# A change to a kernel

A Trainium2 kernel in raw Bass. Each change is traced through the code before it is run; then its result is given, and at the end why.

## The inputs

The reference program's inputs, by name, type and shape:

~~~text
L0_attn_x: float32 [2, 1024, 128]
L0_attn_ln_l_g: float32 [128]
L0_attn_ln_l_b: float32 [128]
L0_attn_ln_g_g: float32 [128]
L0_attn_ln_g_b: float32 [128]
L0_attn_wl_in: float32 [384, 128]
L0_attn_bl_in: float32 [384]
L0_attn_wl_out: float32 [128, 128]
L0_attn_bl_out: float32 [128]
L0_attn_wg_in: float32 [384, 128]
L0_attn_bg_in: float32 [384]
L0_attn_wg_out: float32 [128, 128]
L0_attn_bg_out: float32 [128]
L0_ffn_index_b: int32 [256]
L0_ffn_index_t: int32 [256]
L0_ffn_sw1: float32 [64, 128]
L0_ffn_sb1: float32 [64]
L0_ffn_sw2: float32 [64, 128]
L0_ffn_sb2: float32 [64]
L0_ffn_sw3: float32 [128, 64]
L0_ffn_sb3: float32 [128]
L0_ffn_s_ln_g: float32 [64]
L0_ffn_s_ln_b: float32 [64]
L0_ffn_sg_w: float32 [1, 128]
L0_ffn_sg_b: float32 [1]
L0_ffn_eg_w: float32 [8, 128]
L0_ffn_eg_b: float32 [8]
L0_ffn_exp_bias: float32 [8]
L0_ffn_ew1: float32 [8, 64, 128]
L0_ffn_eb1: float32 [8, 64]
L0_ffn_ew2: float32 [8, 64, 128]
L0_ffn_eb2: float32 [8, 64]
L0_ffn_ew3: float32 [8, 128, 64]
L0_ffn_eb3: float32 [8, 128]
L0_ffn_sel_ln_g: float32 [64]
L0_ffn_sel_ln_b: float32 [64]
L1_attn_w_q: float32 [16, 64, 128]
L1_attn_w_k: float32 [16, 64, 128]
L1_attn_w_v: float32 [16, 64, 128]
L1_attn_w_o: float32 [128, 1024]
L1_ffn_gate_w: float32 [128, 8]
L1_ffn_w1: float32 [8, 128, 512]
L1_ffn_b1: float32 [8, 512]
L1_ffn_w2: float32 [8, 512, 128]
L1_ffn_b2: float32 [8, 128]
L2_attn_ln_w: float32 [2, 128]
L2_attn_ln_b: float32 [2, 128]
L2_attn_Wk: float32 [2, 128, 128]
L2_attn_Wv: float32 [2, 128, 128]
L2_attn_Wr: float32 [2, 128, 128]
L2_attn_Wo: float32 [2, 128, 128]
L2_ffn_wg1: float32 [128, 32]
L2_ffn_bg1: float32 [32]
L2_ffn_wg2: float32 [32, 8]
L2_ffn_w_in: float32 [8, 128, 256]
L2_ffn_w_out: float32 [8, 256, 128]
L3_attn_Wq: float32 [16, 128, 8]
L3_attn_Wk: float32 [16, 128, 8]
L3_attn_Wv: float32 [16, 128, 8]
L3_attn_gn_weight: float32 [128]
L3_attn_gn_bias: float32 [128]
L3_attn_Wout: float32 [128, 128]
L3_ffn_Wg: float32 [128, 8]
L3_ffn_W1: float32 [8, 128, 256]
L3_ffn_b1: float32 [8, 256]
L3_ffn_W2: float32 [8, 256, 128]
L3_ffn_b2: float32 [8, 128]
~~~

## The kernel

This version passes the check below. Parts that the changes do not touch are left out, as marked.

~~~python
from contextlib import ExitStack
import concourse.bass as bass
from concourse import mybir
F32 = mybir.dt.float32
I32 = mybir.dt.int32
BF16 = mybir.dt.bfloat16
ALU = mybir.AluOpType
ACT = mybir.ActivationFunctionType
AX = mybir.AxisListType
P = 128
D = 128
B = 2
T = 1024
NT = B * T // P
TB = T // P
GT = 4
NG = NT // GT
GW = GT * P
NE = 8
EPS = 1e-5
class Steps:
    def __init__(self, eng, sem):
        self.eng, self.sem, self.base, self.k, self.turn, self.per = eng, sem, 0, 0, None, 0
    def done(self, ins):
        ins.then_inc(self.sem, 1)
        self.k += 1
        at = self.base + self.k
        self.eng.wait_ge(self.sem, at if self.turn is None else self.turn * self.per + at)
    def loop(self, turn, per, first=0):
# ... lines 30 to 33 left out
class Core:
    def __init__(self, nc, ctx):
        self.nc, self.ctx, self.shared = nc, ctx, {}
        self.x = self.sb("x", [P, NT, D])
        self.xn = self.sb("xn", [P, NT, D])
        self.xnT = self.sb("xnT", [P, NT * P])
        self.acc = self.sb("acc", [P, NT, D])
        self.ident = self.sb("ident", [P, P])
        self.stat = self.sb("stat", [P, NT, 6])
        self.small = self.sb("small", [P, 24, NT])
# ... lines 44 to 50 stand in the diff
        self.arena = self.sb("arena", [P, 19840])
        h, glowT, route = carve(self.arena, (2, GW), (NT * P,), (6, NT * NE))
        self.moe_h, self.glowT = h, glowT[0:32, :]
# ... lines 54 to 57 left out
    def sb(self, name, shape, dt=F32):
        return self.ctx.enter_context(self.nc.sbuf_tensor(name, shape, dt))
# ... lines 60 to 62 left out
        sem, start = self.shared[name]
# ... lines 64 to 67 left out
    def sem(self, name):
        return self.ctx.enter_context(self.nc.semaphore(name))
def carve(area, *shapes):
    at, out = 0, []
    for shape in shapes:
        n = 1
        for s in shape:
            n *= s
        v = area[:, at:at + n]
        if len(shape) == 2:
            v = v.rearrange("p (a b) -> p a b", b=shape[1])
        elif len(shape) == 3:
            v = v.rearrange("p (a b c) -> p a b c", b=shape[1], c=shape[2])
        out.append(v)
        at += n
    assert at <= area.shape[1], at
    return out
# ... lines 85 to 87 left out
    for _ in range(3):
# ... lines 89 to 91 left out
def token_stats(dve, k, g):
    stat, x = k.stat.rearrange("p t c -> p (t c)"), k.x.rearrange("p t d -> p (t d)")
    for j in range(GT):
        ins = dve.bn_stats(stat[:, bass.ds(g * (GT * 6) + j * 6, 6)], x[:, bass.ds(g * GW + j * D, D)])
    k.stats_given = True
    return ins
def row_stats(dve, st, src, stat, n, width, sm, inner=False, given=False):
# ... lines 99 to 102 left out
    mean, rstd, d, v, t, v2, r2 = (sm[:, k, 0:n] for k in range(7))
# ... lines 104 to 113 left out
    rsqrt(dve, st, v2, rstd, t)
    if inner:
        st.done(dve.tensor_tensor(d, rstd, rstd, ALU.mult))
# ... lines 117 to 119 left out
        st.done(dve.tensor_tensor(rstd, rstd, r2, ALU.mult))
    return mean, rstd
class Signal:
    def __init__(self, sem, start):
        self.sem, self.start = sem, start
    def at(self, n):
        return self.start + n
class Norm:
    def __init__(self, k, n):
# ... lines 129 to 142 stand in the diff
        st.done(ins)
def norm_tensor(pe, k, s):
    for g in range(NG):
        pe.wait_ge(s.rows.sem, s.rows.at(g + 1))
        if g >= 2:
            pe.wait_ge(s.ready.sem, s.ready.at(g - 1))
        for j in range(GT):
            ins = pe.transpose(k.ps[:, 6 + g % 2, j * P:(j + 1) * P], k.xn[:, g * GT + j, :], k.ident[:, :])
        ins.then_inc(s.turned.sem, 1)
def norm_scalar(act, k, s, scale=None, bias=None):
    for g in range(NG):
        act.wait_ge(s.turned.sem, s.turned.at(g + 1))
        dst, src = k.xnT[:, g * GW:(g + 1) * GW], k.ps[:, 6 + g % 2, :]
        if scale is None:
            ins = act.activation(dst, src, ACT.Copy)
        else:
            ins = act.activation(dst, src, ACT.Identity, bias=bias, scale=scale)
# ... lines 160 to 162 left out
        self.norm = Norm(k, n)
        self.nf, self.func, self.w, self.gate = nf, func, w, gate
# ... lines 165 to 171 left out
        self.hidden = k.counted("moe_hidden", NG * NE * nf)
        self.y_mm = k.counted("moe_y_mm", NG * NE * nf)
        self.y_used = k.counted("moe_y_used", NG * NE)
def moe_tensor(pe, k, s):
# ... lines 176 to 178 left out
    if s.gate == "gelu":
        for g in range(NG):
            pe.wait_ge(s.norm.ready.sem, s.norm.ready.at(g + 1))
# ... lines 182 to 184 left out
    pe.wait_ge(s.norm.ready.sem, s.norm.ready.at(NG))
# ... lines 186 to 188 left out
        ins = pe.matmul(k.ps[:, 4, t * NE:(t + 1) * NE], lhs, rhs, start=True, stop=True)
    ins.then_inc(s.logits.sem, 1)
    nf, S = s.nf, NE * s.nf
    with pe.Fori(0, NG) as g:
        def hidden(i):
            pe.wait_ge(s.hidden.sem, s.hidden.at(g * S + i + 1))
            e, f = divmod(i, nf)
            pe.matmul(k.ps[:, i % 2, :], w.w1[:, e, f * P:(f + 1) * P], k.xnT[:, bass.ts(g, GW)],
                      start=True, stop=True).then_inc(s.hidden_mm.sem, 1)
        hidden(0)
        for i in range(S):
# ... lines 200 to 202 left out
            pe.wait_ge(s.hidden.sem, s.hidden.at(g * S + i + 3))
# ... lines 204 to 210 left out
def moe_scalar(act, k, s):
    w = s.w
    act.wait_ge(w.loaded, w.loads)
    if s.hidden.start == 0:
        act.sem_inc(s.hidden.sem, 2)
# ... lines 216 to 223 left out
    S = NE * s.nf
    with act.Fori(0, NG) as g:
        for i in range(S):
# ... lines 227 to 229 left out
            act.activation(w.h[:, i % 2, :], k.ps[:, i % 2, :], s.func, **kw).then_inc(s.hidden.sem, 1)
def moe_vector(dve, st, k, s):
# ... lines 232 to 237 left out
    R = k.route
    lg = k.ps[:, 4, 0:NT * NE].rearrange("p (t e) -> p t e", e=NE)
    m1, m2, i1, tot = (k.small[:, 8 + q, :] for q in range(4))
    def wide(v):
        return v.unsqueeze(2).broadcast_to([P, NT, NE])
# ... lines 243 to 250 left out
    dve.tensor_tensor(R[:, 4], R[:, 0], wide(m1), ALU.subtract).then_inc(s.gap.sem, 1)
# ... lines 252 to 258 left out
    dve.tensor_tensor(k.comb[:, :, :], R[:, 2], wide(tot), ALU.mult).then_inc(s.routed.sem, 1)
# ... lines 260 to 262 left out
    S = NE * s.nf
    with dve.Fori(0, NG) as g:
        st.loop(g, NE * (w.b2 is not None) + 2)
        for e in range(NE):
            dve.wait_ge(s.y_used.sem, s.y_used.at(g * NE + e + 2))
            if w.b2 is not None:
                for j in range(GT):
                    acc, gate = k.acc[:, bass.ds(g * GT + j, 1), :], k.comb[:, bass.ds(g * GT + j, 1), e]
# ... lines 271 to 287 left out
class Causal:
    HEADS, DH = 16, 64
# ... lines 290 to 295 left out
        self.norm, self.w = Norm(k, n), w
# ... lines 297 to 323 left out
def causal_pool(pool, k, s):
    w = s.w
    pool.wait_ge(w.loaded, w.loads)
    pool.wait_ge(s.norm.rows.sem, s.norm.rows.at(1))
# ... lines 328 to 336 left out
def causal_tensor(pe, k, s):
    w, U = s.w, s.U
    norm_tensor(pe, k, s.norm)
    pe.wait_ge(s.norm.ready.sem, s.norm.ready.at(NG))
    def project(what, g, pair, b, bank):
        at = b * T + g * GW
# ... lines 343 to 350 left out
    def scores(f, b, u):
# ... lines 352 to 357 left out
        for i, qt, _, width in s.spans(u):
            for c in range(0, width, GW):
                n = min(GW, width - c)
                for h in range(2):
                    rows = slice(64 * h, 64 * h + 64)
# ... lines 363 to 372 left out
        for i, (_, kt, m, at) in enumerate(s.quads(u)):
# ... lines 374 to 381 left out
    def values(f, b, qts, first=False):
# ... lines 383 to 398 left out
    def output(n, pair):
        pe.wait_ge(s.o_out, n + 1)
        pe.wait_ge(s.wo_slice, pair + 1)
        for j in range(GT):
            for h in range(2):
                rows = slice(64 * h, 64 * h + 64)
# ... lines 405 to 408 left out
    def pair(p, first=False, last=False):
# ... lines 410 to 460 left out
    pair(0, first=True)
# ... lines 462 to 466 left out
def causal_scalar(act, k, s):
# ... lines 468 to 473 left out
    def exp(f, b, u, first=False):
        for h in range(2):
# ... lines 476 to 478 left out
            src = k.ps[:, 2 * h:2 * h + 2, :].rearrange("p a b -> p (a b)")
# ... lines 480 to 484 left out
        for i, (qt, a, m, _) in enumerate(s.quads(u)):
# ... lines 486 to 495 left out
    def pair(p, first=False, last=False):
# ... lines 497 to 517 left out
    pair(0, first=True)
# ... lines 519 to 522 left out
def causal_vector(dve, st, k, s):
    U = s.U
    norm_vector(dve, st, k, s.norm)
    def kv_copy(what, f, b, g, bank):
# ... lines 527 to 529 left out
        else:
            tiles = b * TB + g * GT
            ins = dve.tensor_copy(s.v[:, tiles:tiles + GT, :], k.ps[:, bank, :].rearrange("p (j d) -> p j d", d=P))
        ins.then_inc(s.kv_out, 1)
    def negmax(f, u):
        for h in range(2):
            dve.wait_ge(s.scores, 2 * (f * U + u) + (h + 1))
            src = k.ps[:, 2 * h:2 * h + 2, :].rearrange("p a b -> p (a b)")
# ... lines 538 to 541 left out
        for i, (qt, a, m, _) in enumerate(s.quads(u)):
# ... lines 543 to 557 left out
    def pair(p, first=False, last=False):
# ... lines 559 to 577 left out
    pair(0, first=True)
# ... lines 579 to 587 left out
        ins = token_stats(dve, k, g)
# ... lines 589 to 592 left out
        self.norm = Norm(k, n)
# ... lines 594 to 641 left out
    norm_vector(dve, st, k, None, dst=s.h)
    st.done(dve.memset(s.decay[:, :], s.DECAY))
    for i in range(s.LAYERS):
        norm_vector(dve, st, k, s.norms[i], src=s.h)
# ... lines 646 to 668 left out
class Retention:
    DH = 8
    CHUNKS = NT // B
    def __init__(self, k, n, w):
        self.norm, self.w = Norm(k, n), w
# ... lines 674 to 693 left out
        (self.qm, self.kT, self.qd, self.v, self.kd, self.oT, self.vm, self.S, self.KV, self.gr, self.gs) = carve(
            k.arena, (4, NT * P), (NT * P,), (NT * P,), (NT, P), (NT, P), (NT * P,), (2, 544), (P,), (P,),
            (NG * 6,), (10, B))
# ... lines 697 to 701 left out
def retention_pool(pool, k, s):
    pool.wait_ge(s.norm.ready.sem, s.norm.ready.at(NG))
    pool.memset(s.vm[:, :, :], 0.0).then_inc(s.cleared, 1)
def retention_tensor(pe, k, s):
# ... lines 706 to 708 left out
    for g in range(NG):
        bank, cols = 4 * (g % 2), slice(g * GW, (g + 1) * GW)
        pe.wait_ge(s.norm.ready.sem, s.norm.ready.at(NG if g >= 1 else 1))
# ... lines 712 to 719 left out
        for at, rhs in ((bank + 2, w.wk), (bank + 3, w.wv)):
# ... lines 721 to 725 left out
    def scores(n):
        pe.wait_ge(s.masked, 4 * (n // GT + 1))
        for half in range(2):
# ... lines 729 to 733 left out
            for j in range(2):
                rows = slice(64 * half + 32 * j, 64 * half + 32 * j + 32)
                pe.matmul(k.ps[:, 2 * (i % 3) + j, :], s.kT[rows, n * P:(n + 1) * P],
                          s.qm[rows, :, n * P:(n + 1) * P], start=True, stop=True,
                          tile_position=(rows.start, 0)).then_inc(s.scores, 1)
# ... lines 739 to 772 left out
def retention_scalar(act, k, s):
# ... lines 774 to 776 left out
    for g in range(NG):
        act.wait_ge(s.qd_out, g + 1)
        for m in range(4):
            act.activation(s.qm[:, m, g * GW:(g + 1) * GW], s.qd[:, g * GW:(g + 1) * GW], ACT.Copy,
                           scale=w.rows[:, m:m + 1]).then_inc(s.masked, 1)
    def spread(n):
# ... lines 783 to 786 left out
        dst = s.vm[:, n % 2, :].rearrange("p (m x) -> p m x", x=P + 8)[:, :, 0:P]
# ... lines 788 to 796 left out
def retention_vector(dve, st, k, s):
# ... lines 798 to 800 left out
    def tiles(v):
        return v.rearrange("p (j d) -> p j d", d=P)
    def every(v, n):
        return v[:, :].unsqueeze(1).broadcast_to([P, n, P])
    for g in range(NG):
# ... lines 806 to 816 left out
        dve.tensor_copy(s.v[:, g * GT:(g + 1) * GT, :], tiles(k.ps[:, bank + 3, :])).then_inc(s.kv_out, 1)
# ... lines 818 to 842 left out
    G = s.gs
    parts = s.gr.rearrange("p (b g o c) -> p b (g o) c", b=B, o=2, c=3)
    mean, var, dm = G[:, 0, :], G[:, 1, :], G[:, 2, :]
    d4 = s.KV[:, 0:4 * B].rearrange("p (b c) -> p b c", c=4)
    st.done(dve.tensor_reduce(dm, parts[:, :, :, 1], AX.X, ALU.add))
    dve.tensor_scalar(mean, dm, 0.25, None, ALU.mult).then_inc(s.sums, 1)
# ... lines 849 to 866 left out
    for b in range(B):
        o = s.oT[:, b * T:(b + 1) * T]
        dve.tensor_scalar(o, o, G[:, 8, b:b + 1], G[:, 9, b:b + 1], ALU.mult, ALU.add).then_inc(s.normed, 1)
    for g in range(NG):
        dve.wait_ge(s.y_mm, g + 1)
        x = k.x[:, g * GT:(g + 1) * GT, :]
        dve.tensor_tensor(x, k.ps[:, g, :].rearrange("p (j d) -> p j d", d=D), x, ALU.add)\
            .then_inc(s.y_used, 1)
        dve.wait_ge(s.y_used, g + 1)
        ins = token_stats(dve, k, g)
    st.done(ins)
# ... lines 878 to 883 stand in the diff
        self.u_mm = k.counted("l0_u_mm", NG)
        self.u_out = k.counted("l0_u_out", NG)
        self.gathered = k.counted("l0_gathered", 1)
# ... lines 887 to 895 left out
        self.sig = k.counted("l0_sig", 3)
        self.pre = k.counted("l0_pre", 1)
        self.e_mm = k.counted("l0_e_mm", 1)
        self.e_out = k.counted("l0_e_out", 1)
        self.scattered = k.counted("l0_scattered", 2)
# ... lines 901 to 909 stand in the diff
    for q in range(NE // 2):
        ins = pe.matmul(k.ps[0:NE, 1, 0:D], w.bsel[:, q, :], w.ew3[:, q, :], start=(q == 0), stop=(q == NE // 2 - 1))
    ins.then_inc(w.prep_mm, 1)
def prepare_vector(dve, st, k, w):
    dve.wait_ge(w.loaded, w.loads)
    st.done(dve.memset(w.sb_rows[:, :], 1.0))
    st.done(dve.tensor_scalar(w.sb_rows[:, :], w.sb_rows[:, :], w.ln[:, 1:2], None, ALU.mult))
    st.done(dve.tensor_scalar(w.bsel[:, :, :], w.bmask[:, :, :], w.ln[:, 3:4], None, ALU.mult))
# ... lines 918 to 935 stand in the diff
    for m in range(s.MT):
        pool.iota(s.hotT[:, m, :], pattern=[[1, NT * P]], base=0, channel_multiplier=0,
                  allow_small_or_imprecise_dtypes=True).then_inc(s.onehot.sem, 1)
        pool.wait_ge(s.onehot.sem, s.onehot.at(NT + 2 * m + 1))
        pool.tensor_scalar(s.hotT[:, m, :], s.hotT[:, m, :], w.numberc[:, m:m + 1], None, ALU.is_equal)\
            .then_inc(s.onehot.sem, 1)
def l0moe_tensor(pe, k, s):
    w = s.w
    norm_tensor(pe, k, s.norm)
    if s.first:
        prepare_tensor(pe, k, w)
        pe.wait_ge(w.prep, 2)
    for g in range(NG):
        pe.wait_ge(s.norm.ready.sem, s.norm.ready.at(g + 1))
        for j in range(GT):
            t = g * GT + j
            ins = pe.matmul(k.ps[:, g, j * P:(j + 1) * P], k.xnT[:, t * P:(t + 1) * P], w.sw12[:, :],
                            start=True, stop=True)
        ins.then_inc(s.u_mm.sem, 1)
    pe.wait_ge(s.norm.rows.sem, s.norm.rows.at(NG))
    for t in range(NT):
        pe.wait_ge(s.onehot.sem, s.onehot.at(t + 1))
        ins = pe.matmul(k.ps[:, 4, 0:s.M], k.xn[:, t, :], s.hot[:, t, :], start=(t == 0), stop=(t == NT - 1))
# ... lines 959 to 966 left out
        ins = pe.matmul(k.ps[:, 5, m * 9:m * 9 + 9], s.xmT[:, m * P:(m + 1) * P], w.score[:, :],
                        start=True, stop=True)
    ins.then_inc(s.m_mm.sem, 1)
    def turn(src, n):
        for q in range(2):
            for j in range(4):
                i = 4 * q + j
                ins = pe.transpose(k.ps[:, 6 + q, j * P:(j + 1) * P],
                                   src[:, 2 * i:2 * i + 2, :].rearrange("p a b -> p (a b)"), k.ident[:, :])
            ins.then_inc(s.zT_ps.sem, 1)
    pe.wait_ge(s.z.sem, s.z.at(1))
    pe.wait_ge(s.norm.ready.sem, s.norm.ready.at(NG))
    turn(s.z_sb, 0)
    pe.wait_ge(s.zT.sem, s.zT.at(2))
    pe.wait_ge(s.m_out.sem, s.m_out.at(1))
    for q in range(2):
        for t in range(8 * q, 8 * q + 8):
            j = t % 8 // 2
            rows = slice(64 * (t % 2), 64 * (t % 2) + 64)
            ins = pe.matmul(k.ps[:, 2 * (t % 2) + q, j * P:(j + 1) * P], s.zTs[rows, (t // 2) * P:(t // 2 + 1) * P],
                            w.sw3g[rows, :], start=True, stop=True)
        ins.then_inc(s.s_mm.sem, 1)
# ... lines 989 to 995 stand in the diff
    for m in range(s.MT):
        for q in range(NE // 2):
            pe.matmul(k.ps[:, 5, m * P:(m + 1) * P], s.zTs[:, (4 * m + q) * P:(4 * m + q + 1) * P],
                      w.ew3g[:, q, :], start=(q == 0), stop=False)
        ins = pe.matmul(k.ps[:, 5, m * P:(m + 1) * P], s.cT[0:NE, m * P:(m + 1) * P], w.B3[:, :],
# ... lines 1001 to 1004 left out
    pe.wait_ge(s.onehot.sem, s.onehot.at(NT + 2 * s.MT))
    for t in range(NT):
        for m in range(s.MT):
            ins = pe.matmul(k.ps[:, t // 2, 256 * (t % 2):256 * (t % 2) + P + 2],
                            s.hotT[:, m, t * P:(t + 1) * P], s.scat[:, m, :],
                            start=(m == 0), stop=(m == s.MT - 1))
        if t % (NT // 2) == NT // 2 - 1:
            ins.then_inc(s.scattered.sem, 1)
def l0moe_scalar(act, k, s):
    norm_scalar(act, k, s.norm)
    act.wait_ge(s.u_out.sem, s.u_out.at(NG))
    act.activation(s.s[:, :, :], s.u[:, :, 0:s.H], ACT.Silu).then_inc(s.silu.sem, 1)
    act.wait_ge(s.gathered.sem, s.gathered.at(1))
    act.activation(s.xmT, k.ps[:, 4, 0:s.M], ACT.Copy).then_inc(s.xm.sem, 1)
    act.wait_ge(s.m_out.sem, s.m_out.at(1))
    act.activation(s.rt[:, 1, :], s.rt[:, 0, :], ACT.Sigmoid).then_inc(s.sig.sem, 1)
    act.wait_ge(s.z.sem, s.z.at(1))
    act.activation(s.s[:, :, :], s.um[:, :, 0:s.H], ACT.Silu).then_inc(s.silu.sem, 1)
# ... lines 1023 to 1026 left out
    act.activation(s.mix[:, 2, :], s.mix[:, 1, :], ACT.Exp).then_inc(s.sig.sem, 1)
    act.activation(s.mix[:, 3, :], s.mix[:, 1, :], ACT.Exp, scale=-1.0).then_inc(s.sig.sem, 1)
    act.wait_ge(s.s_mm.sem, s.s_mm.at(2))
    for q in range(2):
        act.wait_ge(s.zT_ps.sem, s.zT_ps.at(q + 3))
        act.activation(s.zTs[:, q * 512:(q + 1) * 512], k.ps[:, 6 + q, :], ACT.Copy).then_inc(s.zT.sem, 1)
    act.wait_ge(s.zT_ps.sem, s.zT_ps.at(5))
# ... lines 1034 to 1056 stand in the diff
        dve.tensor_tensor(s.um[:, 8 * m:8 * m + 8, :].rearrange("p a b -> p (a b)"),
                          k.ps[:, 2 * m:2 * m + 2, :].rearrange("p a b -> p (a b)"), w.eb12[:, :], ALU.add)
    dve.tensor_tensor(s.rt[:, 0, :].rearrange("p (m e) -> p m e", e=9),
                      k.ps[:, 5, 0:18].rearrange("p (m e) -> p m e", e=9),
                      w.score_b[:, :].unsqueeze(1).broadcast_to([P, s.MT, 9]), ALU.add).then_inc(s.m_out.sem, 1)
    MT, R = s.MT, s.rt
    dve.wait_ge(s.sig.sem, s.sig.at(1))
    def by_e(row, lo=0, n=NE):
        return R[:, row, :].rearrange("p (m e) -> p m e", e=9)[:, :, lo:lo + n]
    def wide(v, n=NE):
        return v.unsqueeze(2).broadcast_to([P, MT, n])
    best, diff, ea, eb, w0, w1 = (s.mix[:, i, :] for i in range(6))
    st.done(dve.tensor_tensor(by_e(2), by_e(1, 1), w.exp_b[:, :].unsqueeze(1).broadcast_to([P, MT, NE]), ALU.add))
    st.done(dve.tensor_reduce(best, by_e(2), AX.X, ALU.max))
    st.done(dve.tensor_tensor(by_e(3), by_e(2), wide(best), ALU.is_equal))
    st.done(dve.scalar_tensor_tensor(by_e(3), by_e(3), -float(NE), k.iota8[:, 0:MT, :], ALU.mult, ALU.add))
    st.done(dve.tensor_reduce(best, by_e(3), AX.X, ALU.min))
    st.done(dve.tensor_tensor(by_e(4), by_e(3), wide(best), ALU.is_equal))
    st.done(dve.tensor_tensor(by_e(5), by_e(4), by_e(1, 1), ALU.mult))
# ... lines 1076 to 1092 stand in the diff
            dve.tensor_tensor(s.so[:, 8 * q + odd:8 * q + 8:2, :],
                              k.ps[:, 2 * odd + q, :].rearrange("p (j d) -> p j d", d=P),
                              w.b3[:, :].unsqueeze(1).broadcast_to([P, GT, P]), ALU.add).then_inc(s.s_out.sem, 1)
    dve.tensor_scalar(s.scat[:, :, P], w0, -1.0, None, ALU.add)
    dve.memset(s.scat[:, :, P + 1], 1.0)
    dve.wait_ge(s.e_mm.sem, s.e_mm.at(1))
    dve.tensor_copy(s.scat[:, :, 0:P], k.ps[:, 5, 0:s.M].rearrange("p (m d) -> p m d", d=P)).then_inc(s.e_out.sem, 1)
    cols = k.ps[:, :, :].rearrange("p a (b c) -> p a b c", c=256)
    for half in range(2):
        tiles, banks = slice(half * (NT // 2), (half + 1) * (NT // 2)), slice(4 * half, 4 * half + 4)
        wsum, count, f, r = (s.tot[:, i, tiles] for i in range(4))
# ... lines 1104 to 1108 left out
        st.done(dve.reciprocal(r, count))
# ... lines 1110 to 1124 left out
class Full:
    HEADS, DH = 16, 8
    ROWS = 9 * DH
    MAX_ROW = 96
    QH = T // GW
    RING, SLOTS, PHASES = 3, 4, HEADS * B
    TURNS = PHASES // SLOTS
    MAXIMA = TB * QH
    STEP = MAXIMA + 1
    LOADS, MAX_LOADS = 2 * 3 + 1, 3
    def __init__(self, k, n, w):
        self.norm, self.w, self.n = Norm(k, n), w, n
# ... lines 1137 to 1144 left out
        self.zeroed = k.sem(f"{n}_zeroed")
# ... lines 1146 to 1165 left out
        self.biased = k.sem(f"{n}_biased")
# ... lines 1167 to 1171 left out
        self.stack = stacks.bitcast(BF16).rearrange("p (s c n) -> p s c n", s=self.SLOTS, c=2)
# ... lines 1173 to 1182 left out
    def item(self, t, q, i, alone=False):
        at = (4 if not alone else 0) if i is None else i + (i >= 4 and q != -2)
        if t is None:
            number = at + (self.MAXIMA if q == -1 else 0)
            return number, number % self.RING, number - self.RING + 1
        place = self.STEP * q + at
        number = t * (self.STEP * self.SLOTS) + (self.MAXIMA + self.STEP + place)
        return number, place % self.RING, number - (1 if place < 2 else self.RING - 1)
def full_sync(sp, k, s):
    def store(b):
        for c in range(2):
            sp.wait_ge(s.parts, 2 * b + c + 1)
            sp.dma_start(s.dram[c][:, :, b * T:(b + 1) * T].rearrange("i p n -> p i n"),
                         s.split[:, c, :, b * T:(b + 1) * T]).then_inc(s.stored[b], 16)
    def load(slot, head, b):
        sp.dma_start(s.stack[s.MAX_ROW:s.MAX_ROW + 3, slot, 0, :], s.stack[s.MAX_ROW + 3:s.MAX_ROW + 6, slot, 0, :])\
            .then_inc(s.stacked[slot], 16)
        for i in range(3):
            rows = s.stack[3 * i * s.DH:3 * (i + 1) * s.DH, slot, :, :]
            channels = s.dram[0][i, bass.ds(head * s.DH, s.DH), b * T:(b + 1) * T]
            sp.dma_start(rows[:, 0, :], channels.unsqueeze(0).broadcast_to([3, s.DH, T])).then_inc(s.stacked[slot], 16)
            sp.dma_start(rows[:, 1, :], s.dram[1][:, bass.ds(head * s.DH, s.DH), b * T:(b + 1) * T])\
                .then_inc(s.stacked[slot], 16)
    def max_rows(n, slot):
        sp.wait_ge(s.max_parts, n + 1)
# ... lines 1208 to 1210 left out
    def turn(t, last=False):
        for q in range(s.SLOTS):
            if not (last and q == s.SLOTS - 1):
                max_rows(t * s.SLOTS + (q + 1), (q + 1) % s.SLOTS)
            if not last:
                sp.wait_ge(s.scores, t * (s.SLOTS * TB) + (q + 1) * TB)
                load(q, (t + 1) * (s.SLOTS // B) + q // B, q % B)
    for b in range(B):
        store(b)
        sp.wait_ge(s.stored[b], 16 * 2)
        if b == 0:
            sp.wait_ge(s.zeroed, 1)
# ... lines 1223 to 1225 left out
    max_rows(0, 0)
    with sp.Fori(0, s.TURNS - 1) as t:
        turn(t)
# ... lines 1229 to 1241 stand in the diff
    pool.wait_ge(s.zeroed, 2)
    own = Steps(pool, s.pool_steps)
    lap = 16 * (s.LOADS + s.MAX_LOADS)
# ... lines 1245 to 1250 left out
    def max_parts(n, number, place):
        a, b, c = (s.nmT[0:TB, place, i, :] for i in range(3))
        full, r, zero = s.nmf[0:TB, :], s.nmr[0:TB, :], k.zeros[0:TB, 0:P]
        pool.wait_ge(s.ring_free, number + 1)
        own.done(pool.tensor_tensor(a, full, zero, ALU.add))
        own.done(pool.tensor_tensor(r, full, a, ALU.subtract))
        own.done(pool.tensor_tensor(b, r, zero, ALU.add))
        pool.tensor_tensor(c, r, b, ALU.subtract).then_inc(s.max_parts, 1)
        pool.wait_ge(s.max_parts, n + 1)
    def divide(n, head, b):
        pool.wait_ge(s.divisor, n + 1)
        pool.tensor_tensor(s.acc[:, b * TB:(b + 1) * TB, bass.ds(head * s.DH, s.DH)], s.sums[:, :, 0:s.DH],
                           s.rsum[:, :].unsqueeze(2).broadcast_to([P, TB, s.DH]), ALU.mult).then_inc(s.normalized, 1)
        pool.wait_ge(s.normalized, n + 1)
    def turn(t, first=False, last=False):
        for q in range(s.SLOTS):
# ... lines 1267 to 1269 left out
            if not (last and q == s.SLOTS - 1):
                if q == 0 and not first:
                    pool.wait_ge(s.stacked[s.SLOTS - 1], t * lap)
                if q:
                    pool.wait_ge(s.stacked[q - 1], t * lap + lap)
# ... lines 1275 to 1280 stand in the diff
        own.loop(t, s.SLOTS * 3, first=1)
        turn(t)
    own.end(s.TURNS - 1)
    turn(s.TURNS - 1, last=True)
    divide(s.PHASES - 1, s.HEADS - 1, B - 1)
def full_tensor(pe, k, s):
    w = s.w
    pe.wait_ge(w.loaded, w.loads)
    norm_tensor(pe, k, s.norm)
    for c in range(2):
        for g in range(NG):
            pe.wait_ge(s.norm.ready.sem, s.norm.ready.at(g + 1))
# ... lines 1293 to 1305 left out
        ins = pe.matmul(k.ps[:, 4, 4 * c:4 * c + 4], w.wl[:, c, :], s.xl, start=True, stop=True)
# ... lines 1307 to 1312 left out
    def by_query(t, q, i, slot, laps):
        _, bank, free = s.item(t, q, i)
# ... lines 1315 to 1319 left out
        pe.matmul(k.ps[:, bank, :], s.stack[:, slot, 0, qt * P:(qt + 1) * P],
                  s.stack[:, slot, 1, half * GW:(half + 1) * GW], start=True, stop=True).then_inc(s.ring_full, 1)
    def turn_max(t, q, n, alone=False):
        _, bank, free = s.item(t, q, None, alone)
        pe.wait_ge(s.negmax, n + 1)
        pe.wait_ge(s.ring_free, free)
        pe.transpose(k.ps[0:TB, bank, 0:P], s.nm, k.ident[:, :]).then_inc(s.ring_full, 1)
# ... lines 1327 to 1335 left out
    def values(n, m, place, first=False):
# ... lines 1337 to 1354 left out
    def turn(t, first=False, last=False):
# ... lines 1356 to 1379 left out
    turn(0, first=True)
# ... lines 1381 to 1404 left out
def full_scalar(act, k, s):
    w = s.w
    act.wait_ge(w.loaded, w.loads)
    for g in range(NG):
        act.wait_ge(s.norm.turned.sem, s.norm.turned.at(g + 1))
# ... lines 1410 to 1415 left out
        act.activation(k.xnT[:, g * GW:(g + 1) * GW], k.ps[:, 6 + g % 2, :], ACT.Identity,
                       bias=w.cols[:, 1:2], scale=w.cols[:, 0:1]).then_inc(s.norm.ready.sem, 1)
# ... lines 1418 to 1426 left out
        ins = act.activation(s.qkv[:, c, :], k.ps[:, 4, 4 * c:4 * c + 4], ACT.Identity,
                             bias=(w.scaled[:, 1:2], w.cols[:, 8:9], w.cols[:, 9:10])[c],
                             scale=(s.DH ** -0.5, 1.0, 1.0)[c])
# ... lines 1430 to 1432 left out
    def o_copy(n, first=False):
# ... lines 1434 to 1437 left out
    def turn(t, first=False):
# ... lines 1439 to 1450 left out
    turn(0, first=True)
# ... lines 1452 to 1458 left out
def full_vector(dve, st, k, s):
    w = s.w
    dve.wait_ge(w.loaded, w.loads)
# ... lines 1462 to 1467 stand in the diff
            src, r = (s.q32, s.k32)[c][:, cols], s.r32[:, c * T:(c + 1) * T]
            dve.wait_ge(s.q_out, c * NG + (b + 1) * (NG // B))
            if b:
                dve.wait_ge(s.parts, c + 1)
            a, b_, c_ = (s.split[:, c, i, cols] for i in range(3))
            st.done(dve.tensor_copy(a, src))
            st.done(dve.tensor_tensor(r, src, a, ALU.subtract))
            st.done(dve.tensor_copy(b_, r))
            dve.tensor_tensor(c_, r, b_, ALU.subtract).then_inc(s.parts, 1)
# ... lines 1477 to 1481 left out
    def bij(row):
        return s.loc[:, row, :].rearrange("p (b i j) -> p b i j", b=B, i=2)
    def by_query(c):
        return s.qkv[:, c, :].rearrange("p (b i) -> p b i", b=B).unsqueeze(3).broadcast_to([P, B, 2, 2])
# ... lines 1486 to 1490 left out
    tot = s.loc[:, 5, 0:4].rearrange("p (b i) -> p b i", b=B)
# ... lines 1492 to 1494 left out
    dve.tensor_tensor(bij(2), bij(1), top.unsqueeze(3).broadcast_to([P, B, 2, 2]), ALU.subtract).then_inc(s.local, 1)
# ... lines 1496 to 1504 left out
    def piece(t, q, i, place):
        number, bank, _ = s.item(t, q, i)
        qt, half = divmod(i, s.QH)
        dve.wait_ge(s.ring_full, number + 1)
# ... lines 1509 to 1515 left out
    def max_out(t, q, n, alone=False):
        number, bank, _ = s.item(t, q, None, alone)
        dve.wait_ge(s.ring_full, number + 1)
# ... lines 1519 to 1522 left out
    def sums(n, first=False):
# ... lines 1524 to 1530 left out
        dve.reciprocal(s.rsum[:, :], s.sums[:, :, s.DH]).then_inc(s.divisor, 1)
    def turn(t, first=False, last=False):
        for q in range(s.SLOTS):
# ... lines 1534 to 1536 left out
            if not (last and q == s.SLOTS - 1):
                start, _, _ = s.item(t, q, 0)
# ... lines 1539 to 1554 left out
    turn(0, first=True)
# ... lines 1556 to 1559 left out
    dve.wait_ge(s.biased, 1)
    for g in range(NG):
        dve.wait_ge(s.y_mm, g + 1)
        x = k.x[:, g * GT:(g + 1) * GT, :]
        dve.tensor_tensor(x, k.ps[:, 4 + g, :].rearrange("p (j d) -> p j d", d=D), x, ALU.add).then_inc(s.y_used, 1)
        dve.wait_ge(s.y_used, g + 1)
        ins = token_stats(dve, k, g)
    st.done(ins)
class Weights:
# ... lines 1569 to 1572 left out
    def load(self, eng, dst, src):
        eng.dma_start(dst, src).then_inc(self.loaded, 16)
        self.loads += 16
def moe_weights(k, name, nf, h, b1, b2, gate, area=None):
# ... lines 1577 to 1580 left out
    w.w1, = carve(w.area1, (NE, F))
# ... lines 1582 to 1590 left out
    else:
        w.gate = k.sb(f"{name}_gate", [P, NE])
    return w
def build(nc, ins, out, plan):
    with ExitStack() as ctx:
# ... lines 1596 to 1603 left out
        A2.kvr, A2.wo, A2.ln = k.sb("l2a_kvr", [P, 2, 3, D]), k.sb("l2a_wo", [P, 2, D]), k.sb("l2a_ln", [P, 2, 2])
        A3 = Weights(k, "l3a")
        (A3.wq, A3.wk, A3.wv, A3.wo, A3.mask, A3.kinv, A3.qdec, A3.kdec, A3.block, A3.average, A3.rows, A3.gC,
         A3.gn) = carve(L1w.area2, (P,), (P,), (P,), (D,), (P,), (P,), (P,), (P,), (P,), (P,), (4,), (1,), (2,))
        F0 = Weights(k, "l0f")
        F0.sw12, F0.ew12, F0.score = k.sb("l0_sw12", [P, P]), k.sb("l0_ew12", [P, 1024]), k.sb("l0_score", [P, 9])
# ... lines 1610 to 1618 stand in the diff
        A0.block, A0.bo, A0.blo, A0.scaled = k.sb("l0a_block", [P, P]), k.sb("l0a_bo", [P, D]), k.sb("l0a_blo", [1, D]), k.sb("l0a_scaled", [P, 2])
        stages = []
        for n, name in enumerate(plan):
            if name == "l1ffn":
                stages.append(("moe", Moe(k, f"s{n}", 4, ACT.Gelu, L1w, "lin")))
            if name == "l1attn":
                stages.append(("causal", Causal(k, f"s{n}", A1)))
                stages[-1][1].views(k)
            if name == "l2attn":
                stages.append(("mix", Mix(k, f"s{n}", A2)))
            if name == "l3attn":
                stages.append(("retention", Retention(k, f"s{n}", A3)))
            if name == "l0ffn":
                stages.append(("l0moe", L0Moe(k, f"s{n}", F0)))
                stages[-1][1].first = n == 0
            if name == "l0attn":
                stages.append(("full", Full(k, f"s{n}", A0)))
            if name == "l2ffn":
                stages.append(("moe", Moe(k, f"s{n}", 2, ACT.Gelu, L2w, "gelu")))
            if name == "l3ffn":
                stages.append(("moe", Moe(k, f"s{n}", 2, ACT.Relu, L3w, "lin")))
        out_sem, x_done = k.sem("out"), k.sem("x_done")
        tiles = lambda a: a.rearrange("b (t p) d -> p (b t) d", p=P)
# ... lines 1642 to 1654 stand in the diff
                yield A0, dst[:], ins[f"l0a_{m}"]
            yield A0, A0.bo[:], ins["l0a_bo"].broadcast_to([P, D])
            yield A2, A2.kvr[:, :, :, :], ins["l2_kvr"]
            yield A2, A2.wo[:, :, :], ins["l2_wo"]
            yield A2, A2.ln[:, :, :], ins["l2_ln"]
            for m, dst in (("wq", A3.wq), ("wk", A3.wk), ("wv", A3.wv), ("wo", A3.wo), ("mask", A3.mask),
                           ("kinv", A3.kinv), ("qdec", A3.qdec), ("kdec", A3.kdec), ("block", A3.block),
                           ("average", A3.average), ("rows", A3.rows), ("gC", A3.gC), ("gn", A3.gn)):
                yield A3, dst[:], ins[f"l3_{m}"]
            for m, dst in (("wq", A1.wq), ("wk", A1.wk), ("wv", A1.wv), ("wo", A1.wo)):
                yield A1, dst[:, :], ins[f"l1_{m}"]
            for w, n in ((L1w, "l1"), (L2w, "l2"), (L3w, "l3")):
                yield w, w.w1[:, :, :], ins[f"{n}_w1"]
                yield w, w.w2[:, :, :, :], ins[f"{n}_w2"]
                if n != "l2":
                    yield w, w.b1[:, :], ins[f"{n}_b1"]
                    yield w, w.b2[:, :, :], ins[f"{n}_b2"].unsqueeze(0).broadcast_to([P, NE, D])
                    yield w, w.gate[:, :], ins[f"{n}_gate"]
# ... lines 1673 to 1677 left out
        late = [q for q in todo if q[0] is A3 or q[0] is L3w]
        todo = [q for q in todo if not any(q is r for r in late)]
        for w, _, _ in todo + late:
            w.loads += 16
# ... lines 1682 to 1688 stand in the diff
                if kind == "full":
                    full_sync(sp, k, s)
            used = [s for kind, s in stages if kind == "moe" and s.w is L1w]
            if used:
                sp.wait_ge(used[-1].y_used.sem, used[-1].y_used.at(2 + NG * NE))
            sp.wait_ge(L1w.loaded, L1w.loads)
            for w, dst, src in late:
                sp.dma_start(dst, src).then_inc(w.loaded, 16)
            for w in (A0, F0, A1, A2, A3, L1w, L2w, L3w):
                sp.wait_ge(w.loaded, w.loads)
            sp.wait_ge(x_done, 1)
            sp.dma_start(tiles(out), k.x[:, :, :]).then_inc(out_sem, 16)
            sp.wait_ge(out_sem, 16)
        @block.gpsimd
        def _(pool):
            pool.memset(k.ident[:, :], 0.0).then_inc(k.consts, 1)
# ... lines 1705 to 1707 left out
            pool.affine_select(out=k.ident[:, :], in_=k.ident[:, :], compare_op=ALU.not_equal, fill=1.0,
# ... lines 1709 to 1717 left out
            for kind, s in stages:
# ... lines 1719 to 1722 left out
                if kind == "l0moe":
                    l0moe_pool(pool, k, s)
                if kind == "full":
                    full_pool(pool, k, s)
# ... lines 1727 to 1734 stand in the diff
                if kind == "causal":
                    causal_tensor(pe, k, s)
                if kind == "full":
                    full_tensor(pe, k, s)
                if kind == "l0moe":
                    l0moe_tensor(pe, k, s)
                if kind == "mix":
                    mix_tensor(pe, k, s)
                if kind == "retention":
# ... lines 1744 to 1749 stand in the diff
                if kind == "causal":
                    causal_scalar(act, k, s)
                if kind == "full":
                    full_scalar(act, k, s)
                if kind == "l0moe":
                    l0moe_scalar(act, k, s)
                if kind == "mix":
                    mix_scalar(act, k, s)
                if kind == "retention":
                    retention_scalar(act, k, s)
# ... lines 1760 to 1769 stand in the diff
                if kind == "causal":
                    causal_vector(dve, st, k, s)
                if kind == "full":
                    full_vector(dve, st, k, s)
                if kind == "l0moe":
                    l0moe_vector(dve, st, k, s)
                if kind == "mix":
# ... lines 1777 to 1780 left out
def layout(a):
    import numpy as np
    out = {"x": a["L0_attn_x"]}
    def mixture(n, w1, w2, b1=None, b2=None):
        e, d, f = w1.shape
        out[f"{n}_w1"] = w1.transpose(1, 0, 2)
        out[f"{n}_w2"] = w2.reshape(e, f // P, P, d).transpose(2, 0, 1, 3)
        if b1 is not None:
# ... lines 1789 to 1807 left out
    rows = np.repeat(gamma, dh)
# ... lines 1809 to 1855 left out
    arrays, ins = {}, {}
# ... lines 1857 to 1859 left out
        ins[name] = nc.dram_tensor(f"in_{name}", a.shape, mybir.dt.from_np(a.dtype), kind="ExternalInput").ap()
# ... lines 1861 to 1864 left out
~~~

## The check

Each version is built for the chip and then run in the instruction-level simulator with its race detector on. The run must end, and the outputs must be finite and agree with the reference within bounds. A version can fail by a data race, a semaphore race, a deadlock, NaN or inf, wrong values, a read of memory that it has not written, or a refusal by the build. The simulator fills memory that was never written with NaN and refuses most reads of bytes that still belong to an earlier tile.

## Change 1, to the kernel above

~~~diff
--- before.py
+++ after.py
@@ -44,7 +44,7 @@
         self.ps = ctx.enter_context(nc.psum_tensor("ps", [P, 8, 512], F32))
         self.stats_given = False
         self.steps_sem = self.sem("dve_steps")
-        self.x_in = self.sem("x_in")
+        self.x_in = [self.sem(f"x_in{g}") for g in range(NG)]
         self.consts = self.sem("consts")
         self.comb = self.sb("comb", [P, NT, NE])
         self.iota8 = self.sb("iota8", [P, NT, NE])
@@ -129,14 +129,18 @@
         self.rows = k.counted("rows_normed", NG)
         self.turned = k.counted("turned", NG)
         self.ready = k.counted("xT_ready", NG)
-def norm_vector(dve, st, k, s, inner=False, src=None, dst=None):
+def norm_vector(dve, st, k, s, inner=False, src=None, dst=None, beside=False):
     src = k.x if src is None else src
     dst = k.xn if dst is None else dst
     mean, rstd = row_stats(dve, st, src, k.stat, NT, D, k.small, inner, given=k.stats_given)
     k.stats_given = False
     for t in range(NT):
-        ins = dve.tensor_scalar(dst[:, t, :], src[:, t, :], mean[:, t:t + 1], rstd[:, t:t + 1],
-                                ALU.subtract, ALU.mult)
+        if beside:
+            ins = dve.scalar_tensor_tensor(dst[:, t, :], src[:, t, :], mean[:, t:t + 1],
+                                           rstd[:, t:t + 1].broadcast_to([P, D]), ALU.subtract, ALU.mult)
+        else:
+            ins = dve.tensor_scalar(dst[:, t, :], src[:, t, :], mean[:, t:t + 1], rstd[:, t:t + 1],
+                                    ALU.subtract, ALU.mult)
         if s is not None and t % GT == GT - 1:
             ins.then_inc(s.rows.sem, 1)
     if s is None:
@@ -878,6 +882,7 @@
 class L0Moe:
     H, M = 64, 256
     MT = M // P
+    FLOATS = NT * M + MT * NT * P + 2 * NT * P + 2 * NT * H + NT * D + NT * H + M
     def __init__(self, k, n, w):
         self.norm, self.w = Norm(k, n), w
         self.onehot = k.counted("l0_onehot", NT + 4)
@@ -901,9 +906,9 @@
         (self.hot, self.hotT, self.u, self.um, self.s, self.z_sb, self.so, self.zTs, self.xmT) = carve(
             k.arena, (NT, self.M), (self.MT, NT * P), (NT, P), (NT, P), (NT, self.H), (NT, self.H),
             (NT, D), (NT * self.H,), (self.M,))
-        self.cT, self.scat, self.rt, self.mix, self.tot = carve(
+        self.cT, self.scat, self.rt, self.mix, self.tot, self.gate = carve(
             k.acc.rearrange("p t d -> p (t d)"), (self.MT * P,), (self.MT, P + 2), (12, self.MT * 9), (8, self.MT),
-            (4, NT))
+            (4, NT), (self.MT, NE))
 def prepare_tensor(pe, k, w):
     pe.wait_ge(w.prep, 1)
     pe.matmul(k.ps[:, 0, 0:D], w.sb_rows[0:64, :], w.sw3[0:64, :], start=True, stop=True)
@@ -918,18 +923,23 @@
     dve.engine_nop().then_inc(w.prep, 1)
     dve.tensor_scalar(w.sw3g[:, :], w.sw3[:, :], w.ln[:, 0:1], None, ALU.mult)
     dve.tensor_scalar(w.ew3g[:, :, :], w.ew3[:, :, :], w.ln[:, 2:3], None, ALU.mult)
-    st.done(dve.tensor_copy(w.tmp[:, :], w.ib[:, :]))
-    st.done(dve.scalar_tensor_tensor(w.number[:, :], w.tmp[:, :], float(T), w.it[:, :], ALU.mult, ALU.add))
-    st.done(dve.tensor_copy(w.tmpc[:, :], w.ibc[:, :]))
-    st.done(dve.scalar_tensor_tensor(w.numberc[:, :], w.tmpc[:, :], float(T), w.itc[:, :], ALU.mult, ALU.add))
     dve.wait_ge(w.prep_mm, 1)
     dve.tensor_tensor(w.b3[:, :], k.ps[:, 0, 0:D], w.b3[:, :], ALU.add)
     st.done(dve.tensor_tensor(w.B3[:, :], k.ps[0:NE, 1, 0:D], w.B3[:, :], ALU.add))
     dve.engine_nop().then_inc(w.prep, 1)
+def number_vector(dve, st, w):
+    dve.wait_ge(w.indices, 16 * 5)
+    dve.tensor_copy(w.tmp[:, :], w.ib[:, :])
+    st.done(dve.tensor_copy(w.tmpc[:, :], w.ibc[:, :]))
+    dve.scalar_tensor_tensor(w.number[:, :], w.tmp[:, :], float(T), w.it[:, :], ALU.mult, ALU.add)
+    dve.scalar_tensor_tensor(w.numberc[:, :], w.tmpc[:, :], float(T), w.itc[:, :], ALU.mult, ALU.add)\
+        .then_inc(w.numbered, 1)
+    dve.wait_ge(w.numbered, 1)
 def l0moe_pool(pool, k, s):
     w = s.w
-    pool.wait_ge(s.norm.rows.sem, s.norm.rows.at(1))
-    pool.wait_ge(w.prep, 2)
+    if not s.first:
+        pool.wait_ge(s.norm.rows.sem, s.norm.rows.at(1))
+    pool.wait_ge(w.numbered, 1)
     for t in range(NT):
         pool.tensor_scalar(s.hot[:, t, :], w.number[:, :], w.tokens[:, t:t + 1], None, ALU.is_equal)\
             .then_inc(s.onehot.sem, 1)
@@ -989,7 +999,7 @@
     pe.wait_ge(s.z.sem, s.z.at(2))
     turn(s.z_sb, 2)
     for m in range(s.MT):
-        ins = pe.transpose(k.ps[0:NE, 4, m * P:(m + 1) * P], s.rt[:, 8 + m, 0:NE], k.ident[:, :])
+        ins = pe.transpose(k.ps[0:NE, 4, m * P:(m + 1) * P], s.gate[:, m, :], k.ident[:, :])
     ins.then_inc(s.zT_ps.sem, 1)
     pe.wait_ge(s.zT.sem, s.zT.at(5))
     pe.wait_ge(s.pre.sem, s.pre.at(1))
@@ -1034,23 +1044,25 @@
     act.activation(s.cT[0:NE, :], k.ps[0:NE, 4, 0:s.M], ACT.Copy).then_inc(s.zT.sem, 1)
 def l0moe_vector(dve, st, k, s):
     w = s.w
-    norm_vector(dve, st, k, s.norm)
+    norm_vector(dve, st, k, s.norm, beside=True)
     if s.first:
         prepare_vector(dve, st, k, w)
     for g in range(NG):
         dve.wait_ge(s.u_mm.sem, s.u_mm.at(g + 1))
         dve.tensor_tensor(s.u[:, g * GT:(g + 1) * GT, :], k.ps[:, g, :].rearrange("p (j d) -> p j d", d=P),
                           w.ub[:, :].unsqueeze(1).broadcast_to([P, GT, P]), ALU.add).then_inc(s.u_out.sem, 1)
-    def hidden(n, u):
+    def hidden(n, u, gate=None):
         dve.wait_ge(s.silu.sem, s.silu.at(n + 1))
         if n == 1:
             dve.wait_ge(s.zT_ps.sem, s.zT_ps.at(2))
         st.done(dve.tensor_tensor(s.z_sb[:, :, :], s.s[:, :, :], u[:, :, s.H:], ALU.mult))
         mean, rstd = row_stats(dve, st, s.z_sb, k.stat, NT, s.H, k.small)
-        for i in range(NT):
-            ins = dve.tensor_scalar(s.z_sb[:, i, :], s.z_sb[:, i, :], mean[:, i:i + 1], rstd[:, i:i + 1],
-                                    ALU.subtract, ALU.mult)
-        return ins
+        if gate is not None:
+            st.done(dve.tensor_tensor(rstd, rstd, gate(), ALU.mult))
+        def tokens(v):
+            return v.unsqueeze(2).broadcast_to([P, NT, s.H])
+        st.done(dve.tensor_tensor(s.z_sb[:, :, :], s.z_sb[:, :, :], tokens(mean), ALU.subtract))
+        return dve.tensor_tensor(s.z_sb[:, :, :], s.z_sb[:, :, :], tokens(rstd), ALU.mult)
     hidden(0, s.u).then_inc(s.z.sem, 1)
     dve.wait_ge(s.m_mm.sem, s.m_mm.at(1))
     for m in range(s.MT):
@@ -1076,17 +1088,15 @@
     st.done(dve.tensor_reduce(best, by_e(5), AX.X, ALU.add))
     st.done(dve.tensor_tensor(diff, best, by_e(1, 0, 1).rearrange("p m e -> p (m e)"), ALU.subtract))
     dve.engine_nop().then_inc(s.pre.sem, 1)
-    st.done(hidden(1, s.um))
-    dve.wait_ge(s.sig.sem, s.sig.at(3))
-    st.done(dve.tensor_scalar(w0, ea, 1.0, None, ALU.add))
-    st.done(dve.reciprocal(w0, w0))
-    st.done(dve.tensor_scalar(w1, eb, 1.0, None, ALU.add))
-    st.done(dve.reciprocal(w1, w1))
-    st.done(dve.tensor_tensor(R[:, 8:8 + MT, 0:NE], by_e(4), wide(w1), ALU.mult))
-    for m in range(MT):
-        z = s.z_sb[:, 8 * m:8 * m + 8, :]
-        ins = dve.tensor_tensor(z, z, R[:, 8 + m, 0:NE].unsqueeze(2).broadcast_to([P, NE, s.H]), ALU.mult)
-    ins.then_inc(s.z.sem, 1)
+    def gate():
+        dve.wait_ge(s.sig.sem, s.sig.at(3))
+        dve.tensor_scalar(w0, ea, 1.0, None, ALU.add)
+        st.done(dve.tensor_scalar(w1, eb, 1.0, None, ALU.add))
+        dve.reciprocal(w0, w0)
+        st.done(dve.reciprocal(w1, w1))
+        st.done(dve.tensor_tensor(s.gate, by_e(4), wide(w1), ALU.mult))
+        return s.gate.rearrange("p m e -> p (m e)")
+    hidden(1, s.um, gate).then_inc(s.z.sem, 1)
     for q in range(2):
         dve.wait_ge(s.s_mm.sem, s.s_mm.at(q + 1))
         for odd in range(2):
@@ -1229,13 +1239,6 @@
     turn(s.TURNS - 1, last=True)
 def full_pool(pool, k, s):
     pool.wait_ge(s.w.loaded, s.w.loads)
-    pool.wait_ge(s.norm.rows.sem, s.norm.rows.at(NG))
-    pool.tensor_tensor(k.x[:, :, :], k.x[:, :, :], s.w.bo[:, :].unsqueeze(1).broadcast_to([P, NT, D]), ALU.add)\
-        .then_inc(s.biased, 1)
-    pool.wait_ge(s.biased, 1)
-    pool.memset(s.stack[64:P, :, :, :], 0.0).then_inc(s.biased, 1)
-    pool.wait_ge(s.biased, 2)
-    pool.memset(s.stack[s.MAX_ROW:s.MAX_ROW + 3, :, 1, :], 1.0).then_inc(s.zeroed, 1)
     pool.wait_ge(s.v_out, NG)
     pool.wait_ge(s.zeroed, 1)
     pool.memset(s.vs[:, :, :, :], 1.0).then_inc(s.zeroed, 1)
@@ -1275,6 +1278,8 @@
                 max_parts(n + 1, s.item(t, q, None, last and q == s.SLOTS - 2)[0], (q + 1) % 2)
             if not begin:
                 divide(n - 1, t * (s.SLOTS // B) + (q - 1) // B, (q - 1) % B)
+    pool.tensor_tensor(k.x[:, :, :], k.x[:, :, :], s.w.bo[:, :].unsqueeze(1).broadcast_to([P, NT, D]), ALU.add)\
+        .then_inc(s.biased, 1)
     max_parts(0, s.item(None, -1, None)[0], 0)
     turn(0, first=True)
     with pool.Fori(1, s.TURNS - 1) as t:
@@ -1462,6 +1467,8 @@
     st.done(dve.tensor_scalar(w.scaled[:, 0:1], w.cols[:, 4:5], s.DH ** -0.5, None, ALU.mult))
     dve.tensor_scalar(w.scaled[:, 1:2], w.cols[:, 7:8], s.DH ** -0.5, None, ALU.mult).then_inc(s.biased_q, 1)
     norm_vector(dve, st, k, s.norm, inner=True)
+    st.done(dve.memset(s.stack[64:P, :, :, :], 0.0))
+    dve.memset(s.stack[s.MAX_ROW:s.MAX_ROW + 3, :, 1, :], 1.0).then_inc(s.zeroed, 1)
     for b in range(B):
         for c in range(2):
             cols = slice(b * T, (b + 1) * T)
@@ -1610,9 +1617,10 @@
         F0.ub, F0.eb12, F0.score_b, F0.exp_b = k.sb("l0_ub", [P, P]), k.sb("l0_eb12", [P, 1024]), k.sb("l0_score_b", [P, 9]), k.sb("l0_exp_b", [P, NE])
         F0.sw3g, F0.ew3g, F0.b3, F0.B3 = k.sb("l0_sw3g", [P, D]), k.sb("l0_ew3g", [P, 4, D]), k.sb("l0_b3", [P, D]), k.sb("l0_B3", [NE, D])
         F0.number, F0.numberc, F0.tokens = k.sb("l0_number", [P, 256]), k.sb("l0_numberc", [P, 2]), k.sb("l0_tokens", [P, NT])
-        F0.sw3, F0.ew3, F0.sb_rows, F0.bsel, F0.bmask, F0.ln, F0.tmp, F0.tmpc, ib, it, ibc, itc = carve(
-            k.arena, (D,), (4, D), (P,), (4, NE), (4, NE), (4,), (256,), (2,), (256,), (256,), (2,), (2,))
+        _, F0.sw3, F0.ew3, F0.sb_rows, F0.bsel, F0.bmask, F0.ln, F0.tmp, F0.tmpc, ib, it, ibc, itc = carve(
+            k.arena, (L0Moe.FLOATS,), (D,), (4, D), (P,), (4, NE), (4, NE), (4,), (256,), (2,), (256,), (256,), (2,), (2,))
         F0.ib, F0.it, F0.ibc, F0.itc = (v.bitcast(I32) for v in (ib, it, ibc, itc))
+        F0.indices, F0.numbered = k.sem("l0_indices"), k.sem("l0_numbered")
         F0.prep, F0.prep_mm = k.sem("l0_prep"), k.sem("l0_prep_mm")
         A0 = Weights(k, "l0a")
         A0.wg, A0.wl, A0.cols = k.sb("l0a_wg", [P, 4, P]), k.sb("l0a_wl", [P, 4, P]), k.sb("l0a_cols", [P, 10])
@@ -1642,13 +1650,13 @@
         sp = nc.sync
         block = ctx.enter_context(nc.Block())
         def loads():
-            for m, dst in (("sw12", F0.sw12), ("ew12", F0.ew12), ("score", F0.score), ("ew3", F0.ew3), ("B3", F0.B3),
-                           ("ln", F0.ln), ("bmask", F0.bmask), ("tokens", F0.tokens), ("ibc", F0.ibc), ("itc", F0.itc)):
+            for m, dst in (("ln", F0.ln), ("bmask", F0.bmask), ("sw12", F0.sw12), ("ew3", F0.ew3), ("B3", F0.B3),
+                           ("ew12", F0.ew12), ("score", F0.score)):
                 yield F0, dst[:], ins[f"l0_{m}"]
             for half in range(2):
                 yield F0, F0.sw3[64 * half:64 * half + 64, :], ins["l0_sw3"]
             for m, dst in (("ub", F0.ub), ("eb12", F0.eb12), ("score_b", F0.score_b), ("exp_b", F0.exp_b),
-                           ("b3", F0.b3), ("ib", F0.ib), ("it", F0.it)):
+                           ("b3", F0.b3)):
                 row = ins[f"l0_{m}"]
                 yield F0, dst[:], row.broadcast_to([P, row.shape[1]])
             for m, dst in (("wg", A0.wg), ("wl", A0.wl), ("cols", A0.cols), ("block", A0.block), ("blo", A0.blo)):
@@ -1682,7 +1690,8 @@
         @block.sync
         def _(sp):
             for g in range(NG):
-                sp.dma_start(k.x[:, g * GT:(g + 1) * GT, :], tiles(ins["x"])[:, g * GT:(g + 1) * GT, :]).then_inc(k.x_in, 16)
+                sp.dma_start(k.x[:, g * GT:(g + 1) * GT, :], tiles(ins["x"])[:, g * GT:(g + 1) * GT, :])\
+                    .then_inc(k.x_in[g], 16)
             for w, dst, src in todo:
                 sp.dma_start(dst, src).then_inc(w.loaded, 16)
             for kind, s in stages:
@@ -1727,8 +1736,6 @@
         @block.tensor
         def _(pe):
             pe.wait_ge(k.consts, 8)
-            if stages[0][0] != "l0moe":
-                prepare_tensor(pe, k, F0)
             for kind, s in stages:
                 if kind == "moe":
                     moe_tensor(pe, k, s)
@@ -1744,6 +1751,11 @@
                     retention_tensor(pe, k, s)
         @block.scalar
         def _(act):
+            for m, dst in (("ibc", F0.ibc), ("itc", F0.itc), ("tokens", F0.tokens)):
+                act.dma_start(dst[:], ins[f"l0_{m}"]).then_inc(F0.indices, 16)
+            for m, dst in (("ib", F0.ib), ("it", F0.it)):
+                row = ins[f"l0_{m}"]
+                act.dma_start(dst[:], row.broadcast_to([P, row.shape[1]])).then_inc(F0.indices, 16)
             for kind, s in stages:
                 if kind == "moe":
                     moe_scalar(act, k, s)
@@ -1760,10 +1772,12 @@
         @block.vector
         def _(dve):
             st = Steps(dve, k.steps_sem)
-            dve.wait_ge(k.x_in, 16 * NG)
             dve.wait_ge(k.consts, 8)
-            if stages[0][0] != "l0moe":
-                prepare_vector(dve, st, k, F0)
+            number_vector(dve, st, F0)
+            for g in range(NG):
+                dve.wait_ge(k.x_in[g], 16)
+                ins_ = token_stats(dve, k, g)
+            st.done(ins_)
             for kind, s in stages:
                 if kind == "moe":
                     moe_vector(dve, st, k, s)
~~~

### Trace

1. Hunks in order.
 - `x_in` becomes four semaphores.
 - `norm_vector` gains `beside`, a `scalar_tensor_tensor` form.
 - `L0Moe.FLOATS` is new.
 - `s.gate` is carved from `k.acc`.
 - The number computation moves from `prepare_vector` to `number_vector`, with semaphores `indices` and `numbered`.
 - `l0moe_pool` drops its `prep` wait, and its `rows` wait when first.
 - The PE transpose reads `s.gate`.
 - `hidden` uses two wide operations and folds the gate into `rstd`.
 - `full_pool` loses two memsets and moves the bias add; `full_vector` gains the memsets.
 - The F0 scratch moves behind `FLOATS` in the arena.
 - Five index loads move to the ACT queue.
 - Up-front `prepare_tensor` and `prepare_vector` disappear for plans that do not start with l0moe.
 - `token_stats` runs at the start.

2. Arena sum. `FLOATS` = 4096 + 4096 + 4096 + 2048 + 2048 + 1024 + 256 = 17664. The scratch is 128 + 512 + 128 + 32 + 32 + 4 + 256 + 2 + 256 + 256 + 2 + 2 = 1610. The end is 19274, below 19840, so `assert at <= area.shape[1]` holds. The L0Moe carve has exactly the terms of `FLOATS`, so hot and hotT never overlap ib, tmp or sw3.

3. Acc carve: 256 + 260 + 216 + 16 + 64 + 16 = 828, within 2048. `s.gate` is [P, 2, 8] and its flattening is contiguous.

4. Index loads. ACT issues ibc, itc, tokens, ib and it, each adding 16, so the total is 80. `dve.wait_ge(w.indices, 16 * 5)` needs all of them in full, so no partial count can pass it. All five names left `loads()`, and `w.loads` is counted from that generator, so `loaded` still meets its total.

5. `number_vector`. The copy to tmp has no wait of its own, but the copy to tmpc follows it on VectorE, a strict FIFO, and `st.done` waits for the second completion. Then number and numberc are written, and the increment of `numbered` is on the last. Does Pool read number too early? It waits `numbered` >= 1, which follows both writes. The tokens load is covered through the same chain, since DVE waited 80 first.

6. Pool when first. It writes `s.hot[:, t, :]` for t = 0, middle 8 and 15, then hotT. With no earlier stage the arena has no user there, and the scratch loads land at 17664 and above. PE waits `onehot.at(t + 1)`: 1, 9, 16. hotT needs 20 = NT + 4, from two increments per m. These counts are unchanged.

7. Startup statistics. Group g waits `k.x_in[g]` >= 16, then does four `bn_stats` at columns g*24 + 6j: g=0 gives 0..23, g=3 gives 72..95. `st.done(ins_)` waits for the last of them. `stats_given` is true, so the first norm uses them and then resets the flag. All of x has landed by then as seen by DVE. The lines inside `row_stats` are left out.

8. `beside`. The operand order (out, in0, scalar, in1, op0, op1) agrees with the existing call on `by_e(3)`. It computes (x - mean) * rstd, with rstd repeated by step 0. Both SBUF inputs and the scalar start at partition 0, so the Trainium skill's VectorE hang condition on inputs in different quadrants is not met.

9. `hidden(0)`. After `row_stats`, the subtract over [P, 16, 64] is awaited, then the multiply is returned and increments `z` to 1. `hidden(1)` waits `silu` 2 and `zT_ps` 2, so turn 0 has finished reading z_sb. `gate()` waits `sig` 3. Could that hang? `pre` is incremented by the nop before `hidden(1)`, and the two Exp activations need nothing that DVE makes after that in the printed lines. The old code also waited on `sig` 3 before `z` reached 2, so no new cycle appears.

10. Gate arithmetic. The w0 add, then the w1 add awaited; FIFO completion covers w0. The two reciprocals are treated the same way. The gate is awaited before `rstd * gate`. Flat index 8m + e matches the old slice `8 * m:8 * m + 8` times row m. PE reads `s.gate` after `z.at(2)`, whose increment follows the write. w0 is still complete when `scat` uses it.

11. Full stage zeroing. DVE does the memset of partitions 64..127, awaits it, then memsets rows 96..98 and increments `zeroed` to 1. Pool waits 1 before making 2, and sync waits 1. No second producer can satisfy the first wait. The old memsets ran after `rows.at(NG)`; the new ones follow the norm's row instructions on DVE itself. Neither version orders them against the PE transposes, so that relation is unchanged. The stack carve is left out.

12. Bias add. Pool now has no `rows` wait before writing k.x. Is the norm still reading x? `pool.wait_ge(s.v_out, NG)` precedes it; v depends on `ready`, which depends on `turned` and so on every `rows` increment. The final DVE add waits `biased` >= 1, now the only increment. The following max_parts does not touch x, and the zeroed waits are intact.

13. Removed preparation. For a plan not starting with l0ffn, `stages[-1][1].first = n == 0` is false at the later L0Moe, and nothing printed writes sw3g or ew3g; the matmul on `w.sw3g[rows, :]` would then read unwritten memory. The plan is not printed. The input key `"L0_attn_x"` hints at attention first. Against that, the passing code puts preparation behind the norm specially for `s.first`, loads F0 first, and this change releases Pool for `s.first`; these pay only if l0ffn opens the plan. With l0ffn first, PE runs `prepare_tensor` and waits `prep` 2, and DVE gives both prep increments, as before.

14. Scratch lifetime with l0ffn first. sw3 and ew3 are loaded by sync beyond `FLOATS`, and DVE waits `w.loaded` before reading. A later Causal or Retention stage reuses those bytes only after the l0moe results, which depend on that preparation.

15. Weighing. Everything is ordered if l0ffn opens the plan. The one serious doubt is the plan order; were it otherwise, the first failure would be the read of unwritten sw3g. The riskiest new access is Pool's early read of number and tokens, closed by `pool.wait_ge(w.numbered, 1)` behind the wait for 80. The forecast is a pass, with the plan order as the reserve.

Verdict before the run: it passes the check (chance of passing: 70 in 100).

### Result

The version passed the check. It also gave the right result on a Trainium2 chip.

## Why change 1 passed

A near version failed with a data race:

~~~text
RaceCondition: Single-core race (core 0)
WRITE(arena) without proper synchronization with prior op WRITE(arena) that updates l0f_loaded to 64, but this WRITE only waited on l0f_loaded >= 0. The prior op is SDMA packets on HWDGE queue of SP (qSPDynamicHW) engines 0,1,2,3,4,5,6,7,8,9,10,11,12,13,14,15 (#7 on engine 0).
Prior Instruction I-59 :  SP DMACopy out=[dt.float32@arena_set+128:[[19840, 128], [1, 512]]] in=[dt.float32@in_l0_ew3_set:[[512, 128], [1, 512]]] queue=qSPDynamicHW mode=Copy oob_is_err=True cce_op=AluOpType.bypass single_packet=False ant_dge_precooked=True  update:S[l0f_loaded]+=16
[cut]
~~~

From that version to this one:

~~~diff
--- before.py
+++ after.py
@@ -883,4 +883,5 @@
     H, M = 64, 256
     MT = M // P
+    FLOATS = NT * M + MT * NT * P + 2 * NT * P + 2 * NT * H + NT * D + NT * H + M
     def __init__(self, k, n, w):
         self.norm, self.w = Norm(k, n), w
@@ -1617,6 +1618,6 @@
         F0.sw3g, F0.ew3g, F0.b3, F0.B3 = k.sb("l0_sw3g", [P, D]), k.sb("l0_ew3g", [P, 4, D]), k.sb("l0_b3", [P, D]), k.sb("l0_B3", [NE, D])
         F0.number, F0.numberc, F0.tokens = k.sb("l0_number", [P, 256]), k.sb("l0_numberc", [P, 2]), k.sb("l0_tokens", [P, NT])
-        F0.sw3, F0.ew3, F0.sb_rows, F0.bsel, F0.bmask, F0.ln, F0.tmp, F0.tmpc, ib, it, ibc, itc = carve(
-            k.arena, (D,), (4, D), (P,), (4, NE), (4, NE), (4,), (256,), (2,), (256,), (256,), (2,), (2,))
+        _, F0.sw3, F0.ew3, F0.sb_rows, F0.bsel, F0.bmask, F0.ln, F0.tmp, F0.tmpc, ib, it, ibc, itc = carve(
+            k.arena, (L0Moe.FLOATS,), (D,), (4, D), (P,), (4, NE), (4, NE), (4,), (256,), (2,), (256,), (256,), (2,), (2,))
         F0.ib, F0.it, F0.ibc, F0.itc = (v.bitcast(I32) for v in (ib, it, ibc, itc))
         F0.indices, F0.numbered = k.sem("l0_indices"), k.sem("l0_numbered")
~~~

The riskiest move is in `l0moe_pool`. When `s.first` holds, Pool waits only for `pool.wait_ge(w.numbered, 1)` before writing `s.hot` at the start of the arena. That wait covers the `indices` loads but not `w.loaded`, so sync's F0 loads may still be landing.

The version holds because the scratch carve begins with `(L0Moe.FLOATS,)`. Floats 0 to 17663 belong to hot, hotT and the other L0Moe views, while sw3, ew3 and the rest take 17664 to 19273 of 19840.

In the near version the scratch began at 0, so ew3 covered floats 128 to 639, inside hot. The message names that DMA, with `arena_set+128` and `[1, 512]`. It is the fourth F0 load, hence `l0f_loaded` 64. The second write waited only on `l0f_loaded >= 0`. It is likely Pool's one-hot write, since the message as printed does not name it. In the kernel before the change, `pool.wait_ge(w.prep, 2)` protected the overlap, because DVE gives `prep` only after waiting `w.loaded`.

The rule comes from the message: two writes to the same bytes, a DMA load's and then an engine's, need an order between them, such as a wait on the load's semaphore or on a signal given after such a wait. Disjoint float ranges of the arena, as here, need none.

The trace in hindsight. The forecast was right. Step 2 decided it, with 17664 + 1610 = 19274 and the disjoint carves; step 6 applied it to Pool's early writes. The closing step named the read of number and tokens as the riskiest access, while the near version broke on the write of the arena; steps 2 and 6 had closed that one.
Step 13 rested on an inference about the unprinted plan. The near message does not settle it, since as printed it does not name the second write. The pass is what supports it, since a later L0Moe would have read `sw3g` unwritten as far as the printed lines show. Steps 7, 9, 11 and 12 leaned in part on left-out lines of `row_stats`, the ACT code, the stack carve and the `v_out` producer; the pass shows no fault there.

To carry over. When a change lets an engine start writing a shared arena before the waits that covered earlier DMA loads, add up the float ranges of both carves and check that they are disjoint, or that a wait on the load semaphore remains.
